# Swin transformer block: layer norms, 8 x 8 window attention and MLP

A Trainium2 kernel in raw Bass, and a series of changes to it. Each change is traced through the code, then its result is given.

The kernel runs 32 batches of two image stripes, each batch in eight quads. In the first loop Pool computes the front layer norm ahead of use and subtracts the row maxima, TensorE does the projections, scores and mixing, ScalarE takes exponentials and moves PSUM banks, and VectorE adds biases, finds maxima, normalises heads and adds the projected result to the residual in `x2`. A second loop runs the second norm and the MLP over `x2`, and the sync engine stores each finished batch. Every engine has its own instruction stream, and only semaphore counts order them. Counts such as `small_step`, `normed_ok`, `x2_ok` and `res_loaded` grow by a fixed amount per batch, so each wait names a step of a particular batch.

## The inputs

The reference program's inputs, by name, type and shape:

~~~text
x: float32 [4, 128, 128, 48]
L0_conv_norm1_g: float32 [48]
L0_conv_norm1_b: float32 [48]
L0_conv_qkv_w: float32 [48, 144]
L0_conv_qkv_b: float32 [144]
L0_conv_proj_w: float32 [48, 48]
L0_conv_proj_b: float32 [48]
L0_conv_rel_bias_table: float32 [225, 3]
L0_conv_norm2_g: float32 [48]
L0_conv_norm2_b: float32 [48]
L0_conv_fc1_w: float32 [48, 192]
L0_conv_fc1_b: float32 [192]
L0_conv_fc2_w: float32 [192, 48]
L0_conv_fc2_b: float32 [48]
~~~

## The kernel

This version passes the check below. Parts that the changes do not touch are left out, as marked.

~~~python
from contextlib import ExitStack
import numpy as np
import concourse.bass as bass
from concourse import mybir
from concourse.alu_op_type import AluOpType as ALU
F32 = mybir.dt.float32
F32R = mybir.dt.float32r
ACT = mybir.ActivationFunctionType
AX = mybir.AxisListType
IMAGES, H, W, C = 4, 128, 128, 48
WIN = 8
TOK = WIN * WIN
HEADS = 3
HD = C // HEADS
HID = 4 * C
SCALE = HD ** -0.5
EPS = 1e-5
STRIPES = IMAGES * H // WIN
BATCHES = STRIPES // 2
QUADS = 8
HALF = 4
C2 = 2 * C
ROW = 2 * WIN * C
REL = 2 * WIN - 1
TABLE = REL * REL
CHUNKS = 2 * HID // 128
MIX = 2 * 2 * HD + 2
UNITS = 4
GROUPS = 2 * WIN
PAD = 64
def swin_block(nc, x, n1g, n1b, qkvw, qkvb, projw, projb, table, n2g, n2b, w1, b1, w2, b2, out):
    with ExitStack() as ctx:
        def sb(name, shape, dtype=F32):
            return ctx.enter_context(nc.sbuf_tensor(name, shape, dtype))
        def ps(name):
            return ctx.enter_context(nc.psum_tensor(name, [128, 512], F32))
        def sem(name):
            return ctx.enter_context(nc.semaphore(name))
# ... lines 39 to 153 left out
        QKV_DMAS, TABLE_DMAS, WEIGHT_DMAS = 6, WIN, 21
        SMALL_STEPS = 10
        FRONT_STEPS = 14
        def wait(eng, semaphore, count):
            if not (isinstance(count, int) and count <= 0):
                eng.wait_ge(semaphore, count)
        def batches(eng, body):
            body(0, True, False)
            with eng.Fori(1, BATCHES - 1) as n:
                body(n, False, False)
            body(BATCHES - 1, False, True)
        def front_batches(eng, body):
            body(0, True, False, True)
            with eng.Fori(1, BATCHES - 2) as n:
                body(n, False, False, True)
            body(BATCHES - 2, False, False, False)
            body(BATCHES - 1, False, True, False)
        def x2_batch(n):
            return x2[:, bass.ds(n * ROW, ROW)].rearrange("p (a j c) -> p a j c", a=2, j=WIN)
        def x2_half(n, half):
            return x2_batch(n)[:, :, HALF * half:HALF * half + HALF, :].rearrange("p a j c -> p j a c")
        def broadcast(ap, axis, count):
            shape = list(ap.shape)
            shape.insert(axis, count)
            return ap.unsqueeze(axis).to_broadcast(shape)
        def token_view(tokens, half):
            view = tokens.rearrange("c k (ai j) -> c j (k ai)", j=WIN)
            return view[:, HALF * half:HALF * half + HALF, :]
        block = ctx.enter_context(nc.Block())
        @block.sync
        def _(sp):
            def load_front(n):
                for k in range(QUADS):
                    sp.dma_start(x_in[2 * WIN * k:2 * WIN * k + 2 * WIN, :],
                                 x_front[2 * n + k // HALF, k % HALF]).then_inc(x_loaded, 16)
            for k in range(HALF):
                sp.dma_start(x_in[2 * WIN * k:2 * WIN * k + 2 * WIN, :], x_front[0, k]).then_inc(x_loaded, 16)
            sp.wait_ge(zeroed, 1)
            counts = {qkv_in: 0, table_in: 0, weights_in: 0}
            def load(dst, src, done):
                sp.dma_start(dst, src).then_inc(done, 16)
                counts[done] += 1
            def row(v):
                return v.rearrange("(o n) -> o n", o=1)
            def column(v):
                return v.rearrange("(n o) -> n o", o=1)
            def load_twice(dst, src, done):
                for b in range(2):
                    load(dst[C * b:C * b + C, :], src, done)
# ... lines 203 to 206 left out
            for pi in range(WIN):
                load(pos_in[WIN * pi:WIN * pi + WIN, :, :], bass.AP(
                    table.tensor, REL * pi, [[1, WIN], [TABLE, HEADS], [1, REL * (WIN - 1) + WIN]]), table_in)
            for k in range(QUADS):
                sp.dma_start(x_second[2 * WIN * k:2 * WIN * k + 2 * WIN, :],
                             x_front[2 + k // HALF, k % HALF]).then_inc(second_loaded, 16)
            for a in range(2):
                at = PAD * a
                load(wfc1_in[at:at + C, :], w1, weights_in)
                load(wfc1_in[at + C:at + C + 1, :], row(b1), weights_in)
                load(fc1_gain[at:at + C, :], column(n2g), weights_in)
                load(fc1_shift[:, at + C:at + C + 1], column(n2b), weights_in)
            for h in range(HEADS):
                for a in range(2):
                    at = HD * (2 * h + a)
                    load(wproj[at:at + HD, C * a:C * a + C], projw[HD * h:HD * h + HD, :], weights_in)
            for b in range(2):
                load(wproj[C2:C2 + 1, C * b:C * b + C], row(projb), weights_in)
                at = HID * b
                while at < HID * (b + 1):
                    end = min(HID * (b + 1), (at // 128 + 1) * 128)
                    load(wfc2[at % 128:at % 128 + end - at, at // 128, C * b:C * b + C],
                         w2[at - HID * b:end - HID * b, :], weights_in)
                    at = end
            load(fc2_bias[:, :], row(b2).to_broadcast([128, C]), weights_in)
            assert tuple(counts.values()) == (QKV_DMAS, TABLE_DMAS, WEIGHT_DMAS), counts
            def body(n, more):
                if more:
                    sp.wait_ge(small_step, 10 if isinstance(n, int) else FRONT_STEPS * (n + 1) + 10)
                    load_front(n + 2)
                wait(sp, x2_ok, 2 * n - 1)
                for s in range(2):
                    for a in range(2):
                        sp.dma_start(x2[64 * s:64 * s + 64, bass.ds(n * ROW + a * (ROW // 2), ROW // 2)],
                                     x_back[2 * n + s, a]).then_inc(res_loaded, 16)
            body(0, True)
            with sp.Fori(1, BATCHES - 2) as n:
                body(n, True)
            body(BATCHES - 2, False)
            body(BATCHES - 1, False)
            with sp.Fori(0, BATCHES) as n:
                sp.wait_ge(out_ok, 2 * n + 2)
                for s in range(2):
                    for a in range(2):
                        sp.dma_start(out_back[2 * n + s, a],
                                     x2[64 * s:64 * s + 64, bass.ds(n * ROW + a * (ROW // 2), ROW // 2)]
                                     ).then_inc(stored, 16)
            sp.wait_ge(stored, 64 * BATCHES)
        def norm_sums(pool, done, step):
            mean_even, mean_odd, sq_even, sq_odd = (stats[:, :, f] for f in (1, 4, 2, 5))
            total, gap, squares, gap2, mean, scaled, quarter, variance = (small[:, f, :] for f in range(8))
            pool.tensor_tensor(total, mean_even, mean_odd, ALU.add).then_inc(step, 1)
            pool.tensor_tensor(gap, mean_even, mean_odd, ALU.subtract).then_inc(step, 1)
            pool.tensor_tensor(squares, sq_even, sq_odd, ALU.add).then_inc(step, 1)
            pool.wait_ge(step, done + 3)
            pool.tensor_tensor(gap2, gap, gap, ALU.mult).then_inc(step, 1)
            pool.tensor_scalar(mean, total, 0.5, None, ALU.mult).then_inc(step, 1)
            pool.tensor_scalar(scaled, squares, 1.0 / C, EPS, ALU.mult, ALU.add).then_inc(step, 1)
            pool.wait_ge(step, done + 6)
# ... lines 266 to 268 left out
        def centre(pool, source, groups, step):
            pool.tensor_tensor(centred[:, groups, :], source[:, groups, :], broadcast(small[:, 4, groups], 2, C),
                               ALU.subtract).then_inc(step, 1)
        def root(pool, groups, step):
            pool.tensor_tensor(rstd[:, groups], small[:, 7, groups], minus_half[:, groups], ALU.pow).then_inc(step, 1)
        def scale_half(pool, half, target):
            js = slice(HALF * half, HALF * half + HALF)
            return pool.tensor_tensor(
                target[:, :, js, :],
                centred[:, :, :].rearrange("p (w j) c -> p w j c", w=2)[:, :, js, :],
                broadcast(rstd[:, :].rearrange("p (w j) -> p w j", w=2)[:, :, js], 3, C), ALU.mult)
        @block.gpsimd
        def _(pool):
# ... lines 282 to 305 left out
            pool.affine_select(out=row_mask[:, :, :], in_=row_mask[:, :, :], compare_op=ALU.is_ge, fill=0.0,
                               base=HD - 1, pattern=[[2 * HD, HEADS], [HD, 2]], channel_multiplier=-1
                               ).then_inc(consts_made, 1)
            x_groups = x_in[:, :].rearrange("p (g c) -> p g c", c=C)
            def front_sums(n):
                pool.wait_ge(stats_ok, n + 1)
                norm_sums(pool, FRONT_STEPS * n, small_step)
            def front_centre(n, source=x_groups):
                for w in range(2):
                    centre(pool, source, slice(WIN * w, WIN * w + WIN), small_step)
                pool.wait_ge(small_step, FRONT_STEPS * n + 8)
            def front_root(half, w):
                at = WIN * w + HALF * half
                root(pool, slice(at, at + HALF), small_step)
            def front_scale(n, half):
                pool.wait_ge(small_step, FRONT_STEPS * n + 12 + 2 * half)
                wait(pool, turned, 2 * n - 1 + half)
                scale_half(pool, half, normed[:, :, :].rearrange("p j (w c) -> p w j c", w=2)).then_inc(normed_ok, 1)
            def back_groups(n):
                return x2_batch(n).rearrange("p a j c -> p (a j) c")
            def back_sums(n):
                pool.wait_ge(stats2_ok, n + 1)
                norm_sums(pool, SMALL_STEPS * n, small2_step)
            def back_centre(n):
                centre(pool, back_groups(n), slice(0, GROUPS), small2_step)
                pool.wait_ge(small2_step, SMALL_STEPS * n + 8)
            def back_root(n):
                root(pool, slice(0, GROUPS), small2_step)
                pool.wait_ge(small2_step, SMALL_STEPS * n + 10)
            def back_scale(n, half):
                wait(pool, turned2, 2 * n - 1 + half)
                target = normed2[:, :, :, 0:C].rearrange("p j w c -> p w j c")
                scale_half(pool, half, target).then_inc(normed2_ok, 1)
            def lower(g, k):
                wait(pool, max_ok, g + 1)
                wait(pool, probs_ok, g - 1)
                pool.tensor_tensor(lowered[:, k % 2, :, :], biased[:, k % 2, :, :],
                                   broadcast(row_top[:, k % 2, :], 2, TOK), ALU.subtract).then_inc(lowered_ok, 1)
            front_sums(0)
            front_centre(0)
            for half in range(2):
                front_root(half, 0)
                front_root(half, 1)
                front_scale(0, half)
            front_sums(1)
            front_centre(1, x_second[:, :].rearrange("p (g c) -> p g c", c=C))
            front_root(0, 0)
            front_root(0, 1)
            def body(n, first, last, more):
                for k in range(QUADS):
                    lower(QUADS * n + k, k)
                    if k == 0 and not last:
                        front_root(1, 0)
                        front_root(1, 1)
                    if k == 1 and not last:
                        front_scale(n + 1, 0)
                        front_scale(n + 1, 1)
                    if k == 5 and more:
                        front_sums(n + 2)
                    if k == 6 and more:
                        front_centre(n + 2)
                    if k == 7 and more:
                        front_root(0, 0)
                        front_root(0, 1)
                    if last and k == 2:
                        back_sums(0)
                        back_centre(0)
                    if last and k == 3:
                        back_root(0)
                    if last and k in (4, 5):
                        back_scale(0, k - 4)
            front_batches(pool, body)
            def norm_back(n):
                back_sums(n)
                back_centre(n)
                back_root(n)
                for half in range(2):
                    back_scale(n, half)
            with pool.Fori(1, BATCHES) as n:
                norm_back(n)
        @block.tensor
        def _(pe):
            def turn_tokens(half):
                for m in range(HALF):
                    mm = pe.transpose(x_ps[half][0:C2, 128 * m:128 * m + 128], normed[:, HALF * half + m, :], ident[:, :])
                mm.then_inc(turned, 1)
            def group_tokens(part):
                return tokens_t[:, UNITS * part:UNITS * part + UNITS, :].rearrange("p k t -> p (k t)")
            def project_q(bank, part):
                pe.matmul(bank[0:C2, :], wqkv[:, 0:C2], group_tokens(part), start=True, stop=True).then_inc(q_mm, 1)
            def project_k(bank, part):
                pe.matmul(bank[0:C2, :], wqkv[:, C2:2 * C2], group_tokens(part), start=True, stop=True).then_inc(k_mm, 1)
            def project_v(bank, part):
                for u in range(UNITS):
                    mm = pe.matmul(bank[:, C2 * u:C2 * u + C2], tokens_t[:, UNITS * part + u, :], wqkv[:, 2 * C2:3 * C2],
                                   start=True, stop=True)
                mm.then_inc(v_mm, 1)
            def scores(k):
                part, u = divmod(k, UNITS)
                for a in range(2):
                    at = HEADS * TOK * a
                    mm = pe.matmul(scores_ps[k % 2][:, at:at + HEADS * TOK],
                                   q_blocks[:, part, u, a, :, :].rearrange("p b q -> p (b q)"),
                                   k_blocks[:, part, u, a, :, :].rearrange("p h t -> p (h t)"), start=True, stop=True)
                mm.then_inc(scores_mm, 1)
            def turn_probs(k):
                for h in range(HEADS):
                    mm = pe.transpose(probs_t_ps[:, 128 * h:128 * h + 128],
                                      probs[:, k % 2, h, :, :].rearrange("p a t -> p (a t)"), ident[:, :])
                mm.then_inc(probs_turned, 1)
            def mix(k):
                part, u = divmod(k % QUADS, UNITS)
                for h in range(HEADS):
                    at = MIX * (HEADS * (k % 2) + h)
                    mm = pe.matmul(mixed_ps[:, at:at + MIX], probs_t[:, h, :], v_blocks[:, part, u, h, :],
                                   start=True, stop=True)
                mm.then_inc(mixed_mm, 1)
            def turn_heads(bank, part):
                for u in range(UNITS):
                    mm = pe.transpose(bank[0:C2, 128 * u:128 * u + 128], heads[:, part, u, :], ident[:, :])
                mm.then_inc(heads_turned, 1)
            def project_heads(bank, half):
                for m in range(HALF):
                    mm = pe.matmul(bank[:, C2 * m:C2 * m + C2], heads_t[:, HALF * half + m, :], wproj[:, :],
                                   start=True, stop=True)
                mm.then_inc(proj_mm, 1)
            def turn_tokens2(half):
                for m in range(HALF):
                    mm = pe.transpose(turn2_ps[:, 128 * m:128 * m + 128],
                                      normed2[:, HALF * half + m, :, :].rearrange("p w c -> p (w c)"), ident[:, :])
                mm.then_inc(turned2, 1)
            def fc1_chunk(r, half, chunk):
                wait(pe, hidden_ok, CHUNKS * (r - 1) + chunk + 1)
                bank = fc1_ps[chunk][:, :]
                pe.matmul(bank, wfc1_low[:, 128 * chunk:128 * chunk + 128], tokens2_high[:, half, :],
                          start=True, stop=False)
                terms = {0: ((wfc1_high[:, 0:128], 0),),
                         1: ((wfc1_shared[:, 0, :], 0), (wfc1_shared[:, 1, :], 1)),
                         2: ((wfc1_high[:, HID - 128:HID], 1),)}[chunk]
                for weights, a in terms:
                    mm = pe.matmul(bank, weights, tokens2_both[:, half, a, :], start=False, stop=(weights is terms[-1][0]))
                mm.then_inc(fc1_mm, 1)
            def fc2(half):
                for m in range(HALF):
                    out_m = fc2_ps[half][:, C2 * m:C2 * m + C2]
                    for chunk in range(CHUNKS):
                        mm = pe.matmul(out_m, hidden[:, half, chunk, 128 * m:128 * m + 128],
                                       wfc2[:, chunk, :], start=(chunk == 0), stop=(chunk == CHUNKS - 1))
                mm.then_inc(fc2_mm, 1)
            def fill(n, k, first, last):
                if k == 0:
                    wait(pe, x2_ok, 2 * n - 2)
                    project_q(x_ps[0], 1)
                    if not first:
# ... lines 460 to 466 left out
                if k == 3:
# ... lines 468 to 471 left out
                    if not last:
                        wait(pe, q_ok, 2 * n + 2)
                        wait(pe, normed_ok, 2 * n + 3)
                        turn_tokens(0)
                        wait(pe, heads_t_ok, 2 * n - 1)
                        wait(pe, normed_ok, 2 * n + 4)
                        turn_tokens(1)
                if k == 4:
# ... lines 480 to 484 left out
                    else:
                        wait(pe, heads_t_ok, 2 * n)
                        project_heads(x_ps[3], 0)
                if k == 5:
# ... lines 489 to 498 left out
                if k == 7:
                    if last:
                        wait(pe, tokens2_t_ok, 1)
                        wait(pe, tokens2_block_ok, 1)
                        fc1_chunk(0, 0, 0)
                        wait(pe, x2_ok, 2 * n)
                        fc1_chunk(0, 0, 1)
                        fc1_chunk(0, 0, 2)
                        wait(pe, normed2_ok, 2)
                        turn_tokens2(1)
                    else:
                        if first:
                            wait(pe, weights_ok, 1)
                        wait(pe, x2_ok, 2 * n - 1)
                        project_v(x_ps[3], 0)
            def turn_probs_of(u, k):
                wait(pe, probs_ok, u + 1)
                wait(pe, probs_t_ok, u)
                turn_probs(k)
            def body(n, first, last):
                s0 = QUADS * n
                for k in range(QUADS):
                    if k % UNITS == 0:
                        wait(pe, q_ok, 2 * n + k // UNITS + 1)
                        wait(pe, k_ok, 2 * n + k // UNITS + 1)
                    wait(pe, biased_ok, s0 + k - 1)
                    scores(k)
                    if not (first and k < 2):
                        turn_probs_of(s0 + k - 2, k)
                    fill(n, k, first, last)
                    if not (first and k < 2):
                        wait(pe, probs_t_ok, s0 + k - 1)
                        if k % 2 == 0:
                            wait(pe, heads_ok, 4 * n + k // 2 - 1)
                        if k == 2:
                            wait(pe, v_ok, 2 * n + 1)
                        mix(k - 2)
            pe.wait_ge(zeroed, 1)
            pe.wait_ge(qkv_in, 16 * QKV_DMAS)
            pe.matmul(probs_t_ps[0:C2 + 1, 0:3 * C], shifts[:, :], wqkv_in[:, :], start=True, stop=True
                      ).then_inc(bias_mm, 1)
            pe.wait_ge(consts_made, 1)
# ... lines 541 to 544 left out
            pe.wait_ge(tokens_ok, 2)
            project_q(x_ps[1], 0)
            project_k(x_ps[2], 0)
            project_v(x_ps[3], 0)
            pe.wait_ge(pos_ok, 1)
            pe.matmul(probs_t_ps[:, 0:HEADS * TOK], flip[:, :, :].rearrange("p b q -> p (b q)"),
                      pos_all[:, :, :, :].rearrange("p h i j -> p (h i j)"), start=True, stop=True).then_inc(pos_mm, 1)
            batches(pe, body)
            total = QUADS * BATCHES
            turn_probs_of(total - 2, 0)
            pe.wait_ge(biased_ok, total - 1)
            pe.wait_ge(heads_ok, total // 2 - 2)
            turn_heads(scores_ps[0], 0)
            pe.wait_ge(probs_t_ok, total - 1)
            pe.wait_ge(heads_ok, total // 2 - 1)
            mix(QUADS - 2)
            turn_probs_of(total - 1, 1)
            pe.wait_ge(probs_t_ok, total)
            mix(QUADS - 1)
            def fc1(r, half):
                for chunk in range(CHUNKS):
                    fc1_chunk(r, half, chunk)
            def back(n, first, last):
                for half in range(2):
                    r = 2 * n + half
                    if first and half == 0:
                        continue
                    wait(pe, tokens2_t_ok, r + 1)
                    wait(pe, tokens2_block_ok, r + 1)
                    if first:
                        fc1(r, half)
                        pe.wait_ge(biased_ok, total)
                        pe.wait_ge(heads_ok, total // 2)
                        turn_heads(scores_ps[1], 1)
                    if not (last and half == 1):
                        wait(pe, normed2_ok, r + 2)
                        turn_tokens2(1 - half)
                    if not first:
                        fc1(r, half)
                    wait(pe, hidden_ok, CHUNKS * r)
                    if first:
                        pe.wait_ge(heads_t_ok, 2 * BATCHES)
                    fc2(1 - half)
                    if first:
                        project_heads(mixed_ps, 0)
                        project_heads(probs_t_ps, 1)
            batches(pe, back)
            pe.wait_ge(hidden_ok, CHUNKS * 2 * BATCHES)
            pe.wait_ge(out_ok, 2 * BATCHES - 2)
            fc2(1)
        @block.scalar
        def _(act):
            def tokens_out(half):
                source = x_ps[half][0:C2, :].rearrange("c (j t) -> c j t", j=HALF)
                act.activation(token_view(tokens_t[0:C2, :, :], half), source, ACT.Copy).then_inc(tokens_ok, 1)
            def probs_t_out():
                act.activation(probs_t[:, :, :], probs_t_ps[:, 0:HEADS * 128].rearrange("p (h q) -> p h q", h=HEADS),
                               ACT.Copy).then_inc(probs_t_ok, 1)
            def k_out(part):
                for h in range(HEADS):
                    rows = slice(2 * HD * h, 2 * HD * h + 2 * HD)
                    ins = act.activation(k_blocks[rows, part, :, :, h, :].rearrange("p u a t -> p (u a) t"),
                                         x_ps[2][rows, :].rearrange("p (ua t) -> p ua t", t=TOK), ACT.Copy)
                ins.then_inc(k_ok, 1)
            def v_out(part):
                for a in range(2):
                    rows = slice(TOK * a, TOK * a + TOK)
                    dst = v_blocks[rows, part, :, :, 0:MIX - 2].rearrange("p u h (b a d) -> p (u h) b a d", b=2, a=2)
                    ins = act.activation(dst[:, :, :, a, :], x_ps[3][rows, 0:UNITS * C2].rearrange(
                        "p (uh b d) -> p uh b d", b=2, d=HD), ACT.Copy)
                ins.then_inc(v_ok, 1)
            def exp(k):
                act.activation(probs[:, k % 2, :, :, :].rearrange("p h a t -> p a h t"),
                               lowered[:, k % 2, :, :].rearrange("p (a h) t -> p a h t", a=2), ACT.Exp).then_inc(probs_ok, 1)
            def exp_of(g, k):
                wait(act, lowered_ok, g + 1)
                exp(k)
            def tokens2_out(half):
                act.activation(tokens2_high[:, half, :], turn2_ps[:, :], ACT.Copy).then_inc(tokens2_block_ok, 1)
                for a in range(2):
                    rows = slice(PAD * a, PAD * a + PAD)
                    act.activation(tokens2_both[rows, half, a, :], turn2_ps[rows, :], ACT.Copy).then_inc(tokens2_high_ok, 1)
            def heads_out(bank, part):
                at = 2 * WIN * UNITS * part
                act.activation(heads_t[0:C2, :, at:at + 2 * WIN * UNITS],
                               bank[0:C2, :].rearrange("c (ubi j) -> c j ubi", j=WIN), ACT.Copy).then_inc(heads_t_ok, 1)
            def body(n, first, last):
                s0 = QUADS * n
                for k in range(QUADS):
                    if not (first and k < 2):
                        wait(act, probs_turned, s0 + k - 1)
                        probs_t_out()
                    if not (first and k == 0):
                        exp_of(s0 + k - 1, (k - 1) % QUADS)
                    if k == 0:
                        wait(act, v_mm, 2 * n + 1)
                        v_out(0)
                    if k == 1 and not first:
                        wait(act, heads_turned, 2 * n - 1)
                        heads_out(x_ps[1], 0)
                    if k == 2:
                        wait(act, k_mm, 2 * n + 2)
                        k_out(1)
                    if k == 3:
                        wait(act, v_mm, 2 * n + 2)
                        v_out(1)
                        if not first:
                            wait(act, heads_turned, 2 * n)
                            heads_out(x_ps[2], 1)
                    if k == 4 and not last:
                        for half in range(2):
                            wait(act, turned, 2 * n + 3 + half)
                            tokens_out(half)
                    if k == 6:
                        if last:
                            wait(act, turned2, 1)
                            tokens2_out(0)
                        else:
                            wait(act, k_mm, 2 * n + 3)
                            k_out(0)
            for k in range(HALF, QUADS):
                act.dma_start(x_in[2 * WIN * k:2 * WIN * k + 2 * WIN, :], x_front[1, k % HALF]).then_inc(x_loaded, 16)
            act.wait_ge(consts_made, 1)
            act.activation(heads_t[C2:C2 + 1, :, :], broadcast(ident[C2:C2 + 1, :], 1, WIN), ACT.Copy, bias=1.0,
                           scale=0.0)
            for half in range(2):
                act.wait_ge(turned, half + 1)
                tokens_out(half)
            act.wait_ge(blocks_zeroed, 1)
            act.wait_ge(k_mm, 1)
            k_out(0)
            batches(act, body)
            total = QUADS * BATCHES
            act.wait_ge(probs_turned, total - 1)
            probs_t_out()
            exp_of(total - 1, QUADS - 1)
            act.wait_ge(turned2, 2)
            tokens2_out(1)
            act.wait_ge(heads_turned, 2 * BATCHES - 1)
            heads_out(scores_ps[0], 0)
            act.wait_ge(probs_turned, total)
            probs_t_out()
            def back(n, first, last):
                for half in range(2):
                    r = 2 * n + half
                    if first and half == 1:
                        act.wait_ge(heads_turned, 2 * BATCHES)
                        heads_out(scores_ps[1], 1)
                    if not (first and half == 0) and not (last and half == 1):
                        wait(act, turned2, r + 2)
                        tokens2_out(1 - half)
                    for chunk in range(CHUNKS):
                        wait(act, fc1_mm, CHUNKS * r + chunk + 1)
                        act.activation(hidden[:, half, chunk, :], fc1_ps[chunk][:, :], ACT.Gelu
                                       ).then_inc(hidden_ok, 1)
            batches(act, back)
        @block.vector
        def _(dve):
            def take_stats(source, groups):
                for group in groups:
                    ins = dve.bn_stats(stats[:, group, :], source[:, group, :])
                return ins
            x_groups = x_in[:, :].rearrange("p (g c) -> p g c", c=C)
            def stats_back(n, part):
                return take_stats(x2_batch(n).rearrange("p a j c -> p (a j) c"), range(8 * part, 8 * part + 8))
            dve.wait_ge(x_loaded, 16 * QUADS)
            take_stats(x_groups, range(GROUPS)).then_inc(stats_ok, 1)
            dve.memset(k_blocks[:, :, :, :, :, :], 0.0)
# ... lines 713 to 732 left out
            for m in range(3):
                source = slice(C * m, C * m + C)
                ins = dve.tensor_tensor(
                    wqkv[C2:C2 + 1, C2 * m:C2 * m + C2].rearrange("p (h b d) -> p h b d", h=HEADS, b=2),
                    broadcast(probs_t_ps[C2:C2 + 1, source].rearrange("p (h d) -> p h d", h=HEADS), 2, 2),
                    broadcast(bias_row[C2:C2 + 1, source].rearrange("p (h d) -> p h d", h=HEADS), 2, 2), ALU.add)
            ins.then_inc(qkv_ok, 1)
# ... lines 740 to 743 left out
            def other_weights():
# ... lines 745 to 751 left out
                dve.wait_ge(setup_dve, 3)
                dve.tensor_tensor(wfc1[:, :], x_ps[3][:, 0:HID], wfc1[:, :], ALU.add).then_inc(setup_dve, 1)
                dve.wait_ge(setup_dve, 4)
                dve.tensor_copy(wfc1_high[:, :], wfc1[:, :]).then_inc(setup_dve, 1)
# ... lines 756 to 763 left out
            def q_out(bank, part):
                dve.tensor_tensor(
                    q_blocks[:, part, :, :, :, :].rearrange("p u a b q -> p (u a) b q"),
                    broadcast(bank[0:C2, :].rearrange("p (ua q) -> p ua q", q=TOK), 2, 2),
                    broadcast(broadcast(q_mask[:, :], 1, 2 * UNITS), 3, TOK), ALU.mult).then_inc(q_ok, 1)
            def top(g, k):
                rows = scores_ps[k % 2][:, 0:2 * HEADS * TOK]
                wait(dve, lowered_ok, g - 1)
                dve.tensor_tensor(biased[:, k % 2, :, :].rearrange("p (a h) t -> p a (h t)", a=2),
                                  rows.rearrange("p (a n) -> p a n", a=2), broadcast(pos[:, :], 1, 2), ALU.add
                                  ).then_inc(biased_ok, 1)
                dve.wait_ge(biased_ok, g + 1)
                dve.tensor_reduce(row_top[:, k % 2, :], biased[:, k % 2, :, :], AX.X, ALU.max).then_inc(max_ok, 1)
            def normalise(pair, part, at):
                mixed = mixed_ps[:, 0:2 * HEADS * MIX].rearrange("p (uh m) -> p uh m", m=MIX)
                dve.reciprocal(inv_sum[:, :, :], mixed[:, :, MIX - 2:MIX]).then_inc(inv_ok, 1)
                dve.wait_ge(inv_ok, pair + 1)
                for b in range(2):
                    rows = slice(TOK * b, TOK * b + TOK)
                    own = mixed[rows, :, 2 * HD * b:2 * HD * b + 2 * HD].rearrange("p uh (a d) -> p uh a d", a=2)
                    ins = dve.tensor_tensor(
                        heads[rows, part, at:at + 2, :].rearrange("p u (h a d) -> p (u h) a d", h=HEADS, a=2), own,
                        broadcast(inv_sum[rows, :, :], 3, HD), ALU.mult)
                ins.then_inc(heads_ok, 1)
            def tokens2_rest(r, half):
                for a in range(2):
                    own, other = slice(PAD * a, PAD * a + PAD), slice(PAD * (1 - a), PAD * (2 - a))
                    wait(dve, tokens2_high_ok, 2 * r + a + 1)
                    ins = dve.tensor_tensor(tokens2_both[other, half, a, :], turn2_ps[own, :],
                                            tokens2_both[own, half, a, :].bitcast(F32), ALU.subtract)
                ins.then_inc(tokens2_t_ok, 1)
            def add_proj(n, bank, half):
                tokens = x2_half(n, half)
                dve.wait_ge(proj_mm, 2 * n + half + 1)
                dve.tensor_tensor(tokens, bank[:, 0:HALF * C2].rearrange("p (j a c) -> p j a c", j=HALF, a=2),
                                  tokens, ALU.add).then_inc(x2_ok, 1)
            def stats_front(n, part):
                if part == 0:
                    wait(dve, small_step, FRONT_STEPS * (n - 1) + 3)
                    wait(dve, x_loaded, 16 * QUADS * n)
                ins = take_stats(x_groups, range(WIN * part, WIN * part + WIN))
                if part == 1:
                    ins.then_inc(stats_ok, 1)
            def body(n, first, last, more):
                s0 = QUADS * n
                for k in range(QUADS):
                    if k % 2 == 0 and not (first and k < 4):
                        if k % UNITS == 0:
                            wait(dve, heads_turned, 2 * n - 2 + k // UNITS)
                        wait(dve, mixed_mm, s0 + k - 2)
                        normalise(4 * n + k // 2 - 2, 1 - k // UNITS, k % UNITS)
                    wait(dve, scores_mm, s0 + k + 1)
                    top(s0 + k, k)
                    if k == 1:
                        wait(dve, q_mm, 2 * n + 2)
                        q_out(x_ps[0], 1)
                    if last and k in (1, 4):
                        if k == 1:
                            dve.wait_ge(small_step, FRONT_STEPS * (BATCHES - 1) + 3)
                        else:
                            dve.wait_ge(small2_step, 3)
                        dve.wait_ge(x2_ok, 2 * (k // 4) + 2)
                        stats_back(k // 4, 0)
                        stats_back(k // 4, 1).then_inc(stats2_ok, 1)
                    if more and k in (3, 4):
                        stats_front(n + 2, k - 3)
                    if k == 5 and not first:
                        dve.wait_ge(res_loaded, 64 * n)
                        add_proj(n - 1, x_ps[3], 0)
                    if k == 5 and first:
                        other_weights()
                    if k == 6:
                        if last:
                            tokens2_rest(0, 0)
                        else:
                            wait(dve, q_mm, 2 * n + 3)
                            q_out(x_ps[1], 0)
                    if k == 7 and not first:
                        add_proj(n - 1, x_ps[0], 1)
            dve.wait_ge(small_step, 3)
            dve.wait_ge(second_loaded, 16 * QUADS)
            take_stats(x_second[:, :].rearrange("p (g c) -> p g c", c=C), range(GROUPS)).then_inc(stats_ok, 1)
            dve.wait_ge(pos_mm, 1)
            dve.tensor_copy(pos[:, :], probs_t_ps[:, 0:HEADS * TOK]).then_inc(pos_ready, 1)
            dve.wait_ge(q_mm, 1)
            q_out(x_ps[1], 0)
            dve.wait_ge(pos_ready, 1)
            front_batches(dve, body)
            total = QUADS * BATCHES
            dve.wait_ge(heads_turned, 2 * BATCHES - 2)
            dve.wait_ge(mixed_mm, total - 2)
            normalise(total // 2 - 2, 1, 0)
            tokens2_rest(1, 1)
            dve.wait_ge(mixed_mm, total)
            normalise(total // 2 - 1, 1, 2)
            dve.wait_ge(small2_step, SMALL_STEPS + 3)
            stats_back(2, 0)
            stats_back(2, 1).then_inc(stats2_ok, 1)
            def add_mlp(n, half):
                tokens = x2_half(n, half)
                dve.tensor_tensor(tokens, fc2_ps[half][:, 0:HALF * C2].rearrange("p (j a c) -> p j a c", j=HALF, a=2),
                                  tokens, ALU.add).then_inc(out_ok, 1)
            def back(n, first, last, more):
                for half in range(2):
                    r = 2 * n + half
                    if not (first and half == 0) and not (last and half == 1):
                        tokens2_rest(r + 1, 1 - half)
                    if half == 0 and more and not first:
                        wait(dve, small2_step, SMALL_STEPS * (n + 1) + 3)
                        stats_back(n + 2, 0)
                        stats_back(n + 2, 1).then_inc(stats2_ok, 1)
                    if half == 1:
                        wait(dve, normed2_ok, 2 * n + 2)
                        residual = x2_batch(n).rearrange("p a j c -> p (a j) c")
                        dve.tensor_tensor(residual, residual, broadcast(fc2_bias[:, :], 1, GROUPS),
                                          ALU.add).then_inc(biased2_ok, 1)
                    if not (first and half == 0):
                        if half == 1:
                            wait(dve, biased2_ok, n + 1)
                        wait(dve, fc2_mm, r)
                        add_mlp(n if half else n - 1, 1 - half)
# ... lines 885 to 887 left out
            add_proj(BATCHES - 1, probs_t_ps, 1)
            dve.wait_ge(x2_ok, 2 * BATCHES)
            with dve.Fori(1, BATCHES - 2) as n:
                back(n, False, False, True)
# ... lines 892 to 895 left out
_P = "L0_conv_"
_INS = ["x"] + [_P + n for n in ("norm1_g", "norm1_b", "qkv_w", "qkv_b", "proj_w", "proj_b", "rel_bias_table",
                                 "norm2_g", "norm2_b", "fc1_w", "fc1_b", "fc2_w", "fc2_b")]
def kernel(**inputs):
# ... lines 900 to 903 left out
    for name in _INS:
# ... lines 905 to 909 left out
        args.append(nc.dram_tensor(f"in_{name}", a.shape, mybir.dt.from_np(a.dtype), kind="ExternalInput").ap())
    args.append(nc.dram_tensor("out", (IMAGES, H, W, C), F32, kind="ExternalOutput").ap())
# ... lines 912 to 915 left out
~~~

## The check

Each version is built for the chip and then run in the instruction-level simulator with its race detector on. The run must end, and the outputs must be finite and agree with the reference within bounds. A version can fail by a data race (a PSUM bank conflict among them), a semaphore race, a deadlock, NaN or inf, wrong values, a read of memory that it has not written, or a refusal by the build. The simulator fills memory that was never written with NaN and refuses most reads of bytes that still belong to an earlier tile.

## Change 1, to the kernel above

~~~diff
--- before.py
+++ after.py
@@ -355,18 +355,18 @@
                 for k in range(QUADS):
                     lower(QUADS * n + k, k)
                     if k == 0 and not last:
+                        front_root(0, 0)
+                        front_root(0, 1)
+                    if k == 1 and not last:
                         front_root(1, 0)
                         front_root(1, 1)
-                    if k == 1 and not last:
+                    if k == 2 and not last:
                         front_scale(n + 1, 0)
                         front_scale(n + 1, 1)
-                    if k == 5 and more:
+                    if k == 6 and more:
                         front_sums(n + 2)
-                    if k == 6 and more:
+                    if k == 7 and more:
                         front_centre(n + 2)
-                    if k == 7 and more:
-                        front_root(0, 0)
-                        front_root(0, 1)
                     if last and k == 2:
                         back_sums(0)
                         back_centre(0)
~~~

The change moves the `front_root(0, ...)` calls from the end of a batch to its start and the later front steps one quad on, leaving the code before the loop alone. Two things are to be checked: whether `front_scale` raises `normed_ok` before `turn_tokens` needs it without a circular wait, and whether each count awaited on `small_step` matches the steps issued by then.

`fill` at `k == 3` waits for `normed_ok` `2 * n + 4`. Pool now issues both `front_scale(n + 1, ...)` calls at quad 2, after a `lower` that needs `max_ok` 8n + 3 and `probs_ok` 8n + 1. These rest on `scores(2)` and the exponential of quad 0, neither of which waits for that `fill`. No circle forms.

The code before the loop still issues `front_root(0, 0)` and `front_root(0, 1)` for batch 1, and quad 0 of batch 0 issues both again. Each pair writes the same groups of `rstd`. The last `small_step` wait before them is 14 + 8 = 22 in `front_centre`, below the roots, and `lower(0, 0)` waits only for `max_ok`, which does not depend on them. The second write is unordered with the first: a data race. On a chip this rewrite is harmless, since the Trainium skill's GPSIMD Engine Reference has each core work through its own partitions, and the values are equal.

The repeat also lifts the count to 28 before the second-half roots, so `front_scale(1, 1)` is not held for them. That read comes later in Pool's order.

Verdict: it fails with a data race.

Result: the version failed with a data race.

~~~text
RaceCondition: Single-core race (core 0)
WRITE(rstd) without proper synchronization with prior op WRITE(rstd) which is Pool instruction #50, but this WRITE is only synchronized with Pool instructions through #47.
Prior Instruction I-357 :  PL TensorTensor wait:S[small_step]>=22 out=[dt.float32@rstd_set:[[16, 128], [1, 4]]] in=[dt.float32@small_set+112:[[128, 128], [1, 4]], dt.float32@minus_half_set:[[16, 128], [1, 4]]] op=AluOpType.pow  update:S[small_step]++1
Current Instruction I-361 :  PL TensorTensor out=[dt.float32@rstd_set:[[16, 128], [1, 4]]] in=[dt.float32@small_set+112:[[128, 128], [1, 4]], dt.float32@minus_half_set:[[16, 128], [1, 4]]] op=AluOpType.pow  update:S[small_step]++1
~~~

## Change 2, to the kernel above

~~~diff
--- before.py
+++ after.py
@@ -234,7 +234,6 @@
                 if more:
                     sp.wait_ge(small_step, 10 if isinstance(n, int) else FRONT_STEPS * (n + 1) + 10)
                     load_front(n + 2)
-                wait(sp, x2_ok, 2 * n - 1)
                 for s in range(2):
                     for a in range(2):
                         sp.dma_start(x2[64 * s:64 * s + 64, bass.ds(n * ROW + a * (ROW // 2), ROW // 2)],
~~~

The change removes the sync engine's wait on `x2_ok` before it loads a batch's residual rows into `x2`. Two things are to be checked: whether the bytes of `x2` that each load fills are free when it is issued, and whether `res_loaded` at `64 * n` proves that all transfers of the batch read by `add_proj` have landed.

Each of the four residual loads fills `x2[64 * s:64 * s + 64, bass.ds(n * ROW + a * (ROW // 2), ROW // 2)]`. Together they cover the `ROW` columns of batch n, and `add_proj(n - 1, ...)` works on the columns of batch n - 1. The bytes of two batches are disjoint, so no load overwrites data in use.

Every load adds 16 to `res_loaded`, so a batch adds 64, and VectorE waits for `64 * n` at `k == 5`. For n = 1 the 64 must stand for batch 0. The sync engine's body for n = 1 now issues its loads after `small_step` reaches 14 * 2 + 10 = 38, which `front_centre(2)` supplies without regard to `res_loaded`. Eight loads can be in flight on one semaphore.

The Trainium skill's page "DMA: Bandwidth & Descriptors" says that engines raise the count separately, and that early completions of a later transfer can fill it. Three loads of batch 0 and one of batch 1 also make 64. The wait does not identify batch 0, and `add_proj(0, ...)` may read rows that have not landed.

Verdict: it fails with a semaphore race.

Result: the version failed with a semaphore race.

~~~text
SemaphoreRace: DVE (I-2465) waits for semaphore $116 res_loaded >= 64, which can be met by SP (I-109) (incremented it to 16), SP (I-110) (incremented it to 32), SP (I-111) (incremented it to 48), SP (I-112) (incremented it to 64) and also by SP (I-183) (incremented it to 80), SP (I-194) (incremented it to 96), SP (I-207) (incremented it to 112), SP (I-218) (incremented it to 128): on hardware the wait may pass after either.
~~~

## Change 3, to the kernel above

~~~diff
--- before.py
+++ after.py
@@ -234,7 +234,7 @@
                 if more:
                     sp.wait_ge(small_step, 10 if isinstance(n, int) else FRONT_STEPS * (n + 1) + 10)
                     load_front(n + 2)
-                wait(sp, x2_ok, 2 * n - 1)
+                wait(sp, x2_ok, 2 * n)
                 for s in range(2):
                     for a in range(2):
                         sp.dma_start(x2[64 * s:64 * s + 64, bass.ds(n * ROW + a * (ROW // 2), ROW // 2)],
@@ -349,24 +349,22 @@
                 front_scale(0, half)
             front_sums(1)
             front_centre(1, x_second[:, :].rearrange("p (g c) -> p g c", c=C))
-            front_root(0, 0)
-            front_root(0, 1)
             def body(n, first, last, more):
                 for k in range(QUADS):
                     lower(QUADS * n + k, k)
                     if k == 0 and not last:
+                        front_root(0, 0)
+                        front_root(0, 1)
+                    if k == 1 and not last:
                         front_root(1, 0)
                         front_root(1, 1)
-                    if k == 1 and not last:
+                    if k == 2 and not last:
                         front_scale(n + 1, 0)
                         front_scale(n + 1, 1)
-                    if k == 5 and more:
+                    if k == 6 and more:
                         front_sums(n + 2)
-                    if k == 6 and more:
+                    if k == 7 and more:
                         front_centre(n + 2)
-                    if k == 7 and more:
-                        front_root(0, 0)
-                        front_root(0, 1)
                     if last and k == 2:
                         back_sums(0)
                         back_centre(0)
@@ -825,8 +823,8 @@
                         dve.wait_ge(x2_ok, 2 * (k // 4) + 2)
                         stats_back(k // 4, 0)
                         stats_back(k // 4, 1).then_inc(stats2_ok, 1)
-                    if more and k in (3, 4):
-                        stats_front(n + 2, k - 3)
+                    if more and k in (4, 5):
+                        stats_front(n + 2, k - 4)
                     if k == 5 and not first:
                         dve.wait_ge(res_loaded, 64 * n)
                         add_proj(n - 1, x_ps[3], 0)
~~~

The change raises the sync engine's `x2_ok` wait to `2 * n`, moves the front norm steps and `stats_front` one quad later, and drops the first-half roots before the loop. Two things are to be checked: whether the `small_step` counts match the new order of steps, and whether `add_proj` can raise `x2_ok` to `2 * n` without a load issued after that wait.

A batch spends 14 counts of `small_step`: 8 in `norm_sums`, 2 in `front_centre`, 4 in `front_root`. Before the loop stand 14 + 10 = 24. Quads 0 and 1 add two roots each, giving 26 and 28 in batch 0, which the two `front_scale(1, ...)` calls await at quad 2. Quads 6 and 7 add 10 for batch n + 2, so every later body up to batch 30 starts from the same position.

`stats_front` ends at VectorE's quad 5, before the `top` that Pool's quad 6 needs ahead of `front_sums`. TensorE issues `scores(4)` after its wait for `normed_ok` `2 * n + 4`, so `lower` at quad 4 follows both scales. The later rewrites of `small`, `centred` and `rstd` are therefore ordered.

`add_proj(n - 1, ...)` raises `x2_ok` to `2 * n` at quads 5 and 7 of batch n. It needs `res_loaded` 64n, from sync bodies 0 to n - 1. VectorE also needs `x_loaded` 128(n + 2) at quad 4, from `load_front(n + 2)`, which stands ahead of the raised wait. Nothing behind that wait is required.

Verdict: it passes the check.

Result: the version passed the check.
